# A change to a kernel

A Trainium2 kernel in Tile for eight cores. Each change is traced through the code before it is run; then its result is given, and at the end why.

## The inputs

From the reference program:

~~~python
kernel_name = 'mk_sandwich_d1_jaxref_r8_8942dd'
~~~

The reference program's inputs, by name, type and shape, before any split over the cores:

~~~text
L0_attn_x: bfloat16 [32, 256, 128]
L0_attn_w_qkv: bfloat16 [384, 128]
L0_attn_w_out: bfloat16 [128, 128]
L0_attn_b_out: bfloat16 [128]
L0_attn_random_features: bfloat16 [64, 8]
L0_ffn_wqkv: bfloat16 [2, 128, 1536]
L0_ffn_q_scale: bfloat16 [2, 64]
L0_ffn_k_scale: bfloat16 [2, 64]
L0_ffn_wo: bfloat16 [2, 512, 128]
L0_ffn_ln_g: bfloat16 [2, 128]
L0_ffn_ln_b: bfloat16 [2, 128]
L0_ffn_w1: bfloat16 [2, 128, 682]
L0_ffn_b1: bfloat16 [2, 682]
L0_ffn_w2: bfloat16 [2, 341, 128]
L0_ffn_b2: bfloat16 [2, 128]
~~~

## The kernel

This version passes the check below.

~~~python
import numpy as np
import ml_dtypes
import concourse.bass as bass
from concourse import mybir
BF = mybir.dt.bfloat16
F32 = mybir.dt.float32
AF = mybir.ActivationFunctionType
ALU = mybir.AluOpType
PSUM = bass.MemoryType.PSUM
NEG = -1.0e30
CH = [(0, 128), (128, 128), (256, 85)]
def input_shard_spec():
    return {"L0_attn_x": (("core_a", "core_b", "hbm"), None, None)}
def _consts():
    p = np.arange(128)
    m = np.arange(128)
    I = np.eye(128)
    J = I - 1.0 / 128
    top = (p < 64)[:, None]
    out = {}
    out["ident"] = I
    out["J"] = J
    out["B8"] = (p[:, None] // 8 == m[None] // 8)
    out["NB"] = -0.125 * ((p[:, None] % 32) // 8 == np.arange(256)[None] // 64)
    out["RM"] = 0.125 * ((p[:, None] // 8) % 4 == np.arange(4)[None])
    out["KVM"] = (p[:, None] // 64 == np.arange(16)[None] // 8)
    out["ITOP"] = I * top
    out["IBOT"] = I * ~top
    out["JTOP"] = J * top
    out["JBOT"] = J * ~top
    out["ONESM"] = np.full((128, 128), 1.0 / 128)
    out["IND"] = (p[:, None] // 32 == np.arange(32)[None] // 8)
    out["SEL"] = 0.125 * ((p[:, None] % 32) // 8 == m[None] // 32)
    j = np.arange(128)[:, None]
    q = np.arange(64)[None]
    reg = np.where(j < 64, j >= q, (j - 64) <= q)
    first = np.where(j < 64, False, (j - 64) <= q)
    reg = np.where(reg, 0.0, NEG)
    first = np.where(first, 0.0, NEG)
    out["MASK"] = np.concatenate([first, reg, reg, reg] * 2, axis=1)
    f = (p % 32).astype(np.float64)
    half_idx = 2.0 * f
    inv = 1.0 / 10000.0 ** (half_idx / 64)
    t = np.arange(256)
    fr = inv[:, None] * t[None]
    base = (half_idx + 0.4 * 64) / (1.4 * 64)
    sc = base[:, None] ** ((t[None] - 128) / 32.0)
    out["TCq"] = 8.0 * np.cos(fr) * sc
    out["TSq"] = 8.0 * np.sin(fr) * sc
    out["TCk"] = np.cos(fr) / sc
    out["TSk"] = np.sin(fr) / sc
    return out
def kernel(tc, ins, outs):
    nc = tc.nc
    with nc.allow_low_precision(reason="bf16 intermediates"):
        _body(tc, nc, ins, outs)
def _body(tc, nc, ins, outs):
    out = outs[0]
    cd = _consts()
    early = ["ident", "J", "B8", "NB", "RM", "KVM"]
    late = [k for k in cd if k not in early]
    pools = []
    def pool(name, bufs, **kw):
        cm = tc.tile_pool(name=name, bufs=bufs, **kw)
        pools.append(cm)
        return cm.__enter__()
    cp = pool("const", 1)
    wk = pool("work", 2)
    big = pool("pbig", 2, space=PSUM)
    mid = pool("pmid", 4, space=PSUM)
    def BIG():
        return big.tile([128, 2, 512], F32, name="big", tag="big")
    def MID(dt=F32):
        return mid.tile([128, 512 if dt == F32 else 1024], dt, name="mid", tag="mid")
    x = ins["L0_attn_x"].flatten_outer_dims() if hasattr(ins["L0_attn_x"], "flatten_outer_dims") else ins["L0_attn_x"][:, :, :].rearrange("b n d -> (b n) d")
    xt = []
    for hf in range(2):
        t = cp.tile([128, 4, 128], BF, name=f"xt{hf}")
        nc.sync.dma_start(out=t[:], in_=x[hf * 512:(hf + 1) * 512, :].rearrange("(t p) d -> p t d", p=128))
        xt.append(t)
    C = {}
    def load_consts(names, tag):
        arr = np.concatenate([np.asarray(cd[k], dtype=np.float32) for k in names], axis=1).astype(ml_dtypes.bfloat16)
        d = nc.inline_tensor(arr, name=f"cst_{tag}")
        t = cp.tile([128, arr.shape[1]], BF, name=f"c_{tag}")
        nc.scalar.dma_start(out=t[:], in_=d[:, :])
        o = 0
        for k in names:
            n = cd[k].shape[1]
            C[k] = t[:, o:o + n]
            o += n
    wq_raw = cp.tile([128, 3, 128], BF, name="wq_raw")
    nc.sync.dma_start(out=wq_raw[:], in_=ins["L0_attn_w_qkv"][:, :].rearrange("(t p) d -> p t d", p=128))
    load_consts(early, "early")
    rf_raw = cp.tile([64, 8], BF, name="rf_raw")
    nc.sync.dma_start(out=rf_raw[:], in_=ins["L0_attn_random_features"][:, :])
    wo_raw = cp.tile([128, 128], BF, name="wo_raw")
    nc.sync.dma_start(out=wo_raw[:], in_=ins["L0_attn_w_out"][:, :])
    bo_col = cp.tile([128, 1], BF, name="bo_col")
    nc.sync.dma_start(out=bo_col[:], in_=ins["L0_attn_b_out"][:].rearrange("(p o) -> p o", o=1))
    load_consts(late, "late")
    wqkv = []
    for l in range(2):
        t = wk.tile([128, 1024], BF, name=f"wqk_raw{l}", tag="ef8")
        nc.sync.dma_start(out=t[:], in_=ins["L0_ffn_wqkv"][l][:, 0:1024])
        t2 = cp.tile([128, 512], BF, name=f"wv{l}")
        nc.sync.dma_start(out=t2[:], in_=ins["L0_ffn_wqkv"][l][:, 1024:1536])
        wqkv.append((t, t2))
    wo = cp.tile([128, 2, 4, 128], BF, name="wo")
    for l in range(2):
        nc.scalar.dma_start(out=wo[:, l], in_=ins["L0_ffn_wo"][l].rearrange("(c p) d -> p c d", p=128))
    w1r = cp.tile([128, 2, 682], BF, name="w1r")
    nc.scalar.dma_start(out=w1r[:], in_=ins["L0_ffn_w1"][:, :, :].rearrange("l p f -> p l f"))
    w2 = cp.tile([128, 2, 3, 128], BF, name="w2")
    for l in range(2):
        nc.scalar.dma_start(out=w2[:, l, 0:2, :], in_=ins["L0_ffn_w2"][l, 0:256, :].rearrange("(c p) d -> p c d", p=128))
    nc.scalar.dma_start(out=w2[0:85, :, 2, :], in_=ins["L0_ffn_w2"][:, 256:341, :].rearrange("l p d -> p l d"))
    b1row = cp.tile([1, 2, 682], BF, name="b1row")
    nc.sync.dma_start(out=b1row[:], in_=ins["L0_ffn_b1"][:, :].rearrange("(o l) f -> o l f", o=1))
    qkrow = cp.tile([1, 2, 2, 64], BF, name="qkrow")
    nc.sync.dma_start(out=qkrow[:, 0], in_=ins["L0_ffn_q_scale"][:, :].rearrange("(o l) f -> o l f", o=1))
    nc.sync.dma_start(out=qkrow[:, 1], in_=ins["L0_ffn_k_scale"][:, :].rearrange("(o l) f -> o l f", o=1))
    cols = cp.tile([128, 3, 2], BF, name="cols")
    for i, k in enumerate(["L0_ffn_ln_g", "L0_ffn_ln_b", "L0_ffn_b2"]):
        nc.sync.dma_start(out=cols[:, i, :], in_=ins[k][:, :].rearrange("l (p o) -> p l o", o=1)[:, :, 0])
    one = cp.tile([1, 128], BF, name="one")
    nc.gpsimd.memset(one[:], 1.0)
    onec = cp.tile([128, 1], BF, name="onec")
    nc.gpsimd.memset(onec[:], 1.0)
    eps = cp.tile([128, 3], F32, name="eps")
    nc.gpsimd.memset(eps[:, 0:1], 1e-5)
    nc.gpsimd.memset(eps[:, 1:2], 1e-6)
    nc.gpsimd.memset(eps[:, 2:3], 1e-37)
    E5, E6, ETINY = eps[:, 0:1], eps[:, 1:2], eps[:, 2:3]
    order = {"le": [], "gelu": [], "pre": None}
    def after(a, b, why):
        tc.add_manual_dep(a.ins, b.ins.name, mybir.DependencyInfo(mybir.DependencyClass.NoSync, mybir.DependencyReason.DATA), reason=why)
    def preload():
        p = nc.scalar.preload_act_table_set("natural_log_exp_and_others")
        for g in order["gelu"]:
            after(p, g, "table")
        order["gelu"] = []
        order["pre"] = p
    def act(o, i, f, **kw):
        a = nc.scalar.activation(o, i, f, **kw)
        if f in (AF.Ln, AF.Exp):
            after(a, order["pre"], "table")
            order["le"].append(a)
        elif f == AF.Gelu:
            for b in order["le"]:
                after(a, b, "table")
            order["gelu"].append(a)
        return a
    preload()
    def rsqrt_small(o, var, n):
        lv = wk.tile([128, n], F32, name="lv")
        act(lv[:], var, AF.Ln, bias=E5)
        act(o, lv[:], AF.Exp, scale=-0.5)
    pt = MID(BF)
    for i in range(3):
        nc.tensor.transpose(pt[:, i * 128:(i + 1) * 128], wq_raw[:, i, :], C["ident"])
    WT = cp.tile([128, 3, 128], BF, name="WT")
    nc.vector.tensor_copy(out=WT[:].rearrange("p a b -> p (a b)"), in_=pt[:, 0:384])
    rep = cp.tile([64, 16, 8], BF, name="rep")
    nc.vector.tensor_copy(out=rep[:], in_=rf_raw[:].unsqueeze(1).broadcast_to([64, 16, 8]))
    ps = MID()
    nc.tensor.matmul(ps[:, 0:64], rep[:].rearrange("p a b -> p (a b)"), C["ident"][0:64, 0:64], start=True, stop=True)
    RFb = cp.tile([128, 4, 64], BF, name="RFb")
    RMf = cp.tile([128, 4], F32, name="RMf")
    nc.vector.tensor_copy(out=RMf[:], in_=C["RM"])
    for i in range(4):
        nc.vector.tensor_scalar(out=RFb[:, i, :], in0=ps[:, 0:64], scalar1=RMf[:, i:i + 1], scalar2=None, op0=ALU.mult)
    ps = MID()
    nc.tensor.matmul(ps[:, 0:128], wo_raw[:], C["J"], start=True, stop=True)
    WOc = cp.tile([128, 128], BF, name="WOc")
    nc.vector.tensor_copy(out=WOc[:], in_=ps[:, 0:128])
    ps = MID()
    nc.tensor.matmul(ps[0:1, 0:128], bo_col[:], C["J"], start=True, stop=True)
    bor = cp.tile([1, 128], BF, name="bor")
    nc.vector.tensor_copy(out=bor[:], in_=ps[0:1, 0:128])
    wqk = []
    for l in range(2):
        t = cp.tile([128, 4, 2, 4, 32], BF, name=f"wqk{l}")
        for sg in range(4):
            nc.gpsimd.tensor_copy(out=t[:, sg], in_=wqkv[l][0][:, sg * 256:(sg + 1) * 256].rearrange("p (h e f) -> p e h f", h=4, e=2))
        wqk.append(t)
    ps = MID()
    rep2 = cp.tile([1, 2, 2, 2, 4, 32], BF, name="rep2")
    for l in range(2):
        for s in range(2):
            nc.gpsimd.tensor_copy(out=rep2[:, l, s], in_=qkrow[:, s, l].rearrange("o (e f) -> o e f", e=2).unsqueeze(2).broadcast_to([1, 2, 4, 32]))
    for l in range(2):
        for s in range(2):
            for e in range(2):
                i = (l * 2 + s) * 2 + e
                nc.tensor.matmul(ps[:, i:i + 1], rep2[:, l, s, e].rearrange("o a b -> o (a b)"), one[:, 0:1], start=True, stop=True)
    scl = cp.tile([128, 2, 2, 2, 2], F32, name="scl")
    v = scl[:].rearrange("p l s e n -> p (l s e) n")
    nc.vector.tensor_copy(out=v[:, :, 0], in_=ps[:, 0:8])
    nc.vector.tensor_scalar(out=v[:, :, 1], in0=ps[:, 0:8], scalar1=-1.0, scalar2=None, op0=ALU.mult)
    TAB = {}
    for l in range(2):
        for s in range(2):
            tcs = cp.tile([128, 2, 2, 256], BF, name=f"tab{l}{s}")
            for e in range(2):
                nc.gpsimd.tensor_scalar(out=tcs[:, 0, e, :], in0=C["TCq" if s == 0 else "TCk"], scalar1=scl[:, l, s, e, 0:1], scalar2=None, op0=ALU.mult)
                nc.gpsimd.tensor_scalar(out=tcs[:, 1, e, :], in0=C["TSq" if s == 0 else "TSk"], scalar1=scl[:, l, s, e, e:e + 1], scalar2=None, op0=ALU.mult)
            TAB[l, s] = tcs
    colsf = cp.tile([128, 3, 2], F32, name="colsf")
    nc.vector.tensor_copy(out=colsf[:], in_=cols[:])
    w1 = cp.tile([128, 2, 682], BF, name="w1")
    for l in range(2):
        nc.gpsimd.tensor_scalar(out=w1[:, l], in0=w1r[:, l], scalar1=colsf[:, 0, l:l + 1], scalar2=None, op0=ALU.mult)
    ps = MID()
    for l in range(2):
        for ag in range(2):
            for c, (c0, cn) in enumerate(CH):
                i = (l * 2 + ag) * 3 + c
                f0 = ag * 341 + c0
                nc.tensor.matmul(ps[0:cn, i:i + 1], w1r[:, l, f0:f0 + cn], cols[:, 1, l:l + 1], start=True, stop=False)
                nc.tensor.matmul(ps[0:cn, i:i + 1], b1row[:, l, f0:f0 + cn], one[:, 0:1], start=False, stop=True)
    bias1 = cp.tile([128, 2, 2, 3], F32, name="bias1")
    b1v = bias1[:].rearrange("p l a c -> p (l a) c")
    p1v = ps[:, 0:12].rearrange("p (a c) -> p a c", c=3)
    nc.vector.tensor_copy(out=b1v[:, :, 0:2], in_=p1v[:, :, 0:2])
    nc.vector.tensor_copy(out=b1v[0:85, :, 2:3], in_=p1v[0:85, :, 2:3])
    ps = MID()
    nc.tensor.matmul(ps[0:1, 0:128], cols[:, 2, 1:2], C["J"], start=True, stop=True)
    b2r = cp.tile([1, 128], BF, name="b2r")
    nc.vector.tensor_copy(out=b2r[:], in_=ps[0:1, 0:128])
    w2s = cp.tile([128, 3], F32, name="w2s")
    w2c = cp.tile([128, 3, 128], BF, name="w2c")
    for c, (c0, cn) in enumerate(CH):
        nc.vector.tensor_reduce(out=w2s[0:cn, c:c + 1], in_=w2[0:cn, 1, c, :], axis=mybir.AxisListType.X, op=ALU.add)
        nc.vector.tensor_scalar(out=w2s[0:cn, c:c + 1], in0=w2s[0:cn, c:c + 1], scalar1=1.0 / 128, scalar2=None, op0=ALU.mult)
        nc.vector.tensor_scalar(out=w2c[0:cn, c, :], in0=w2[0:cn, 1, c, :], scalar1=w2s[0:cn, c:c + 1], scalar2=None, op0=ALU.subtract)
    hT = {}
    for hf in range(2):
        for i in range(5):
            t = cp.tile([128, 2, 258], BF, name=f"hT{hf}_{i}")
            nc.gpsimd.memset(t[64:128, :, 0:1], 0.0)
            nc.gpsimd.memset(t[0:64, :, 256:258], 0.0)
            hT[hf, i] = t
    vbuf = {}
    for hf in range(2):
        va = cp.tile([128, 4, 8, 17], BF, name=f"va{hf}")
        nc.gpsimd.memset(va[:, :, :, 16:17], 1.0)
        vbuf["a", hf] = va
        for b in range(2):
            t = cp.tile([128, 2, 4, 2, 32], BF, name=f"kvp{hf}{b}")
            nc.gpsimd.memset(t[:], 0.0)
            vbuf["kv", hf, b] = t
        t = cp.tile([128, 4, 512], BF, name=f"vB{hf}")
        nc.gpsimd.memset(t[0:64, 0, :], 0.0)
        vbuf["B", hf] = t
        for g in range(2):
            t = cp.tile([128, 2, 64 + 512], BF, name=f"kr{hf}{g}")
            nc.gpsimd.memset(t[:, :, 0:64], 0.0)
            vbuf["kr", hf, g] = t
    x1s = {}
    def put_h(dst, src, bias=None):
        s = src.rearrange("p (b t) -> p b t", b=2)
        if bias is None:
            act(dst[0:64, :, 0:256], s[0:64], AF.Copy)
            act(dst[64:128, :, 1:257], s[64:128], AF.Copy)
        else:
            act(dst[0:64, :, 0:256], s[0:64], AF.Identity, bias=bias[0:64])
            act(dst[64:128, :, 1:257], s[64:128], AF.Identity, bias=bias[64:128])
    def ln_stats(src, n=4):
        st = wk.tile([128, n, 6], F32, name="bst")
        mv = wk.tile([128, n, 2], F32, name="mv")
        for t in range(n):
            nc.vector.bn_stats(out=st[:, t, :], in_=src[:, t, :])
            nc.vector.bn_aggr(out=mv[:, t, :], in_=st[:, t, :])
        r = wk.tile([128, n], F32, name="rstd")
        rsqrt_small(r[:], mv[:, :, 1], n)
        return mv, r
    def ln_apply(o, src, mv, r):
        for t in range(4):
            nc.vector.tensor_scalar(out=o[:, t, :], in0=src[:, t, :], scalar1=mv[:, t, 0:1], scalar2=r[:, t:t + 1], op0=ALU.subtract, op1=ALU.mult)
    def transpose4(src):
        pt = MID(BF)
        for t in range(4):
            nc.tensor.transpose(pt[:, t * 128:(t + 1) * 128], src[:, t, :], C["ident"])
        return pt
    def stage_attn(hf):
        xx = xt[hf]
        mv, r = ln_stats(xx)
        xn = wk.tile([128, 4, 128], BF, name="xn", bufs=1)
        ln_apply(xn, xx, mv, r)
        pt = transpose4(xn)
        xnT = wk.tile([128, 512], BF, name="xnT")
        nc.vector.tensor_copy(out=xnT[:], in_=pt[:, 0:512])
        qk = BIG()
        for i in range(2):
            nc.tensor.matmul(qk[:, i, :], WT[:, i, :], xnT[:], start=True, stop=True)
        qkT = wk.tile([128, 2, 512], BF, name="qkT")
        nc.vector.tensor_copy(out=qkT[:], in_=qk[:])
        sq = wk.tile([128, 2, 512], BF, name="sqa", tag="sq")
        act(sq[:], qk[:], AF.Square)
        vps = MID()
        for t in range(4):
            nc.tensor.matmul(vps[:, t * 128:(t + 1) * 128], xnT[:, t * 128:(t + 1) * 128], WT[:, 2, :], start=True, stop=True)
        va = vbuf["a", hf]
        nc.vector.tensor_copy(out=va[:, :, :, 0:16], in_=vps[:].rearrange("p (t a b) -> p t a b", t=4, a=8))
        nps = BIG()
        for i in range(2):
            nc.tensor.matmul(nps[:, i, :], C["B8"], sq[:, i, :], start=True, stop=True)
        lnn = wk.tile([128, 2, 512], F32, name="lnn", tag="lnt", bufs=1)
        act(lnn[:], nps[:], AF.Ln, bias=ETINY)
        nrm = wk.tile([128, 2, 512], BF, name="nrm")
        act(nrm[:], lnn[:], AF.Exp, scale=0.5)
        RF = RFb[:].rearrange("p a b -> p (a b)")
        kp = wk.tile([128, 2, 2, 1024], BF, name="kp", tag="big8")
        for b in range(2):
            for gp in range(2):
                pk = BIG()
                for tl in range(2):
                    for gi in range(2):
                        g = gp * 2 + gi
                        s = slice(32 * g, 32 * g + 32)
                        tk = slice((b * 2 + tl) * 128, (b * 2 + tl + 1) * 128)
                        nc.tensor.matmul(pk[:, gi, tl * 256:(tl + 1) * 256], qkT[s, 1, tk], RF[s], start=True, stop=False, tile_position=(32 * g, 0))
                    for gi in range(2):
                        g = gp * 2 + gi
                        s = slice(32 * g, 32 * g + 32)
                        tk = slice((b * 2 + tl) * 128, (b * 2 + tl + 1) * 128)
                        nc.tensor.matmul(pk[:, gi, tl * 256:(tl + 1) * 256], nrm[s, 1, tk], C["NB"][s], start=False, stop=True, tile_position=(32 * g, 0))
                act(kp[:, b, :, gp * 512:(gp + 1) * 512].rearrange("p t (g f) -> p g t f", g=2), pk[:].rearrange("p g (t f) -> p g t f", t=2), AF.Exp)
        for b in range(2):
            kvps = MID()
            kvv = kvps[:, 0:136].rearrange("p (g r c) -> p g r c", g=4, r=2)
            for p in range(8):
                for tl in range(2):
                    nc.tensor.matmul(kvv[:, p // 2, p % 2, :], kp[:, b, tl, p * 128:(p + 1) * 128], va[:, b * 2 + tl, p, :], start=(tl == 0), stop=(tl == 1))
            kvp = vbuf["kv", hf, b]
            km = C["KVM"].unsqueeze(1).broadcast_to([128, 4, 16])
            for r_ in range(2):
                nc.vector.tensor_tensor(out=kvp[:, 0, :, r_, 16 * r_:16 * r_ + 16], in0=kvv[:, :, r_, 0:16], in1=km, op=ALU.mult)
                nc.vector.tensor_tensor(out=kvp[:, 1, :, r_, 16 * r_:16 * r_ + 16], in0=kvv[:, :, r_, 16:17].broadcast_to([128, 4, 16]), in1=km, op=ALU.mult)
        qp = wk.tile([128, 2, 2, 2, 512], BF, name="qp", tag="ef8")
        for gq in range(2):
            for r_ in range(2):
                pq = BIG()
                for gi in range(2):
                    g = gq * 2 + gi
                    s = slice(32 * g, 32 * g + 32)
                    nc.tensor.matmul(pq[:, gi, :], RF[s, r_ * 128:(r_ + 1) * 128], qkT[s, 0, :], start=True, stop=False, tile_position=(32 * g, 0))
                for gi in range(2):
                    g = gq * 2 + gi
                    s = slice(32 * g, 32 * g + 32)
                    nc.tensor.matmul(pq[:, gi, :], C["NB"][s, r_ * 128:(r_ + 1) * 128], nrm[s, 0, :], start=False, stop=True, tile_position=(32 * g, 0))
                act(qp[:, gq, :, r_, :], pq[:], AF.Exp)
        nd = BIG()
        for b in range(2):
            kvp = vbuf["kv", hf, b]
            for n in range(2):
                for r_ in range(2):
                    for g in range(4):
                        nc.tensor.matmul(nd[32 * g:32 * g + 32, n, b * 256:(b + 1) * 256], kvp[:, n, g, r_, :], qp[:, g // 2, g % 2, r_, b * 256:(b + 1) * 256],
                                         start=(r_ == 0), stop=(r_ == 1), tile_position=(0, 32 * g))
        lnd = wk.tile([128, 512], F32, name="lnd", tag="lnt", bufs=1)
        act(lnd[:], nd[:, 1, :], AF.Ln, bias=E6)
        rden = wk.tile([128, 512], F32, name="rden", tag="f32b")
        act(rden[:], lnd[:], AF.Exp, scale=-1.0)
        oT = wk.tile([128, 512], BF, name="oTa", bufs=1)
        nc.vector.tensor_tensor(out=oT[:], in0=nd[:, 0, :], in1=rden[:], op=ALU.mult)
        aps = MID()
        av = aps[:].rearrange("p (t d) -> p t d", t=4)
        for t in range(4):
            nc.tensor.matmul(av[:, t, :], oT[:, t * 128:(t + 1) * 128], WOc[:], start=True, stop=False)
            nc.tensor.matmul(av[:, t, :], one[:], bor[:], start=False, stop=True)
        mv, r = ln_stats(av)
        x1 = cp.tile([128, 4, 128], F32, name=f"x1_{hf}")
        for t in range(4):
            nc.vector.scalar_tensor_tensor(out=x1[:, t, :], in0=av[:, t, :], scalar=r[:, t:t + 1], in1=xx[:, t, :], op0=ALU.mult, op1=ALU.add)
        x1s[hf] = x1
        mv, r = ln_stats(x1)
        y = wk.tile([128, 4, 128], BF, name="y", bufs=1)
        ln_apply(y, x1, mv, r)
        pt = transpose4(y)
        put_h(hT[hf, 0], pt[:, 0:512])
    def resid(o, h, a, bmat, start=False):
        nc.tensor.matmul(o, a, h[:, :, 0:256], start=start, stop=False)
        nc.tensor.matmul(o, bmat, h[:, :, 1:257], start=False, stop=True)
    def stage_qkv(hf, l):
        h = hT[hf, 2 * l]
        hv = h[:, :, 0:256]
        vA = wk.tile([128, 4, 512], BF, name="vA")
        vB = vbuf["B", hf]
        ef8 = wk.tile([128, 4, 2, 512], BF, name="ef8", tag="ef8")
        efs = []
        ssC = MID()
        for gi in range(4):
            s, g = gi // 2, gi % 2
            ef = BIG()
            for e in range(2):
                wv = wqk[l][:, s * 2 + g, e].rearrange("p h f -> p (h f)")
                nc.tensor.matmul(ef[:, e, :], wv, hv, start=True, stop=True)
            eb = ef8[:, gi]
            act(eb, ef[:], AF.Copy)
            sq = wk.tile([128, 2, 512], BF, name="sq")
            nc.gpsimd.tensor_tensor(out=sq[:], in0=eb, in1=eb, op=ALU.mult)
            for e in range(2):
                nc.tensor.matmul(ssC[32 * gi:32 * gi + 32, :], C["IND"], sq[:, e, :], start=(e == 0), stop=(e == 1), tile_position=(0, 32 * gi))
            efs.append(eb)
        for t in range(4):
            vps = MID()
            nc.tensor.matmul(vps[:], h[:, t // 2, (t % 2) * 128:(t % 2) * 128 + 128], wqkv[l][1][:], start=True, stop=True)
            act(vA[:, t, :], vps[:], AF.Copy)
        nc.sync.dma_start(out=vB[64:128, :, :], in_=vA[0:64, :, :])
        nc.sync.dma_start(out=vB[0:64, 1:4, :], in_=vA[64:128, 0:3, :])
        lns = wk.tile([128, 512], F32, name="lns", tag="f32b")
        act(lns[:], ssC[:], AF.Ln, bias=ETINY)
        nc.vector.tensor_scalar(out=lns[:], in0=lns[:], scalar1=float(np.log(1e-24)), scalar2=None, op0=ALU.max)
        rr = wk.tile([128, 512], BF, name="rr")
        act(rr[:], lns[:], AF.Exp, scale=-0.5)
        A, T = {}, {}
        for gi in range(4):
            s, g = gi // 2, gi % 2
            rB = MID()
            nc.tensor.matmul(rB[:], C["SEL"][32 * gi:32 * gi + 32, :], rr[32 * gi:32 * gi + 32, :], start=True, stop=True, tile_position=(32 * gi, 0))
            qn = wk.tile([128, 2, 512], BF, name="qn")
            nc.vector.tensor_tensor(out=qn[:], in0=efs[gi], in1=rB[:].unsqueeze(1).broadcast_to([128, 2, 512]), op=ALU.mult)
            a = wk.tile([128, 2, 512], BF, name="A", tag=f"A{gi}" if s == 0 else "Ak")
            tt = wk.tile([128, 2, 512], BF, name="T", tag=f"T{gi}" if s == 0 else "Tk")
            for n, dst in ((0, a), (1, tt)):
                tb = TAB[l, s][:, n].unsqueeze(2).broadcast_to([128, 2, 2, 256])
                nc.vector.tensor_tensor(out=dst[:].rearrange("p e (b t) -> p e b t", b=2), in0=qn[:].rearrange("p e (b t) -> p e b t", b=2), in1=tb, op=ALU.mult)
            if s == 1:
                kr = vbuf["kr", hf, g]
                nc.vector.tensor_tensor(out=kr[:, 0, 64:576], in0=a[:, 0], in1=tt[:, 1], op=ALU.add)
                nc.vector.tensor_tensor(out=kr[:, 1, 64:576], in0=a[:, 1], in1=tt[:, 0], op=ALU.add)
            A[gi], T[gi] = a, tt
        return vA, A, T
    def stage_att(hf, l, vA, A, T):
        vB = vbuf["B", hf]
        P = {}
        P8 = wk.tile([128, 4, 2, 512], BF, name="P8", tag="big8")
        den = MID()
        for g in range(2):
            kr = vbuf["kr", hf, g]
            S = [BIG(), BIG()]
            for w in range(8):
                qs = slice(w * 64, w * 64 + 64)
                for n, (e, src) in enumerate(((0, A[g][:, 0]), (0, T[g][:, 1]), (1, A[g][:, 1]), (1, T[g][:, 0]))):
                    for i in range(4):
                        rs = slice(32 * i, 32 * i + 32)
                        nc.tensor.matmul(S[i // 2][:, i % 2, qs], kr[rs, e, w * 64:w * 64 + 128], src[rs, qs], start=(n == 0 and w == 0), stop=False, tile_position=(32 * i, 0), skip_group_check=True)
            for i in range(4):
                nc.tensor.matmul(S[i // 2][:, i % 2, :], C["ident"], C["MASK"], start=False, stop=True, skip_group_check=True)
            for hp in range(2):
                p = P8[:, g * 2 + hp]
                act(p[:], S[hp][:], AF.Exp)
                for i in range(2):
                    P[g * 4 + hp * 2 + i] = p[:, i, :]
        for hd in range(8):
            for w in range(8):
                c0 = 64 * (w % 2)
                nc.tensor.matmul(den[c0:c0 + 64, (w // 2) * 8 + hd:(w // 2) * 8 + hd + 1], P[hd][:, w * 64:w * 64 + 64], onec[:], start=True, stop=True, tile_position=(0, c0))
        rd = wk.tile([128, 2, 16], F32, name="rd")
        nc.vector.reciprocal(out=rd[:].rearrange("p a b -> p (a b)"), in_=den[:, 0:32])
        oT = wk.tile([128, 4, 512], BF, name="oT", bufs=1)
        for tp in range(2):
            ops = BIG()
            for ti in range(2):
                t = tp * 2 + ti
                for hd in range(8):
                    for o in range(2):
                        w = 2 * t + o
                        V = vA if o else vB
                        nc.tensor.matmul(ops[64 * o:64 * o + 64, ti, hd * 64:hd * 64 + 64], P[hd][:, w * 64:w * 64 + 64], V[:, t, hd * 64:hd * 64 + 64], start=True, stop=True, tile_position=(0, 64 * o))
            on = wk.tile([128, 2, 512], BF, name="on")
            nc.vector.tensor_tensor(out=on[:].rearrange("p t (a b) -> p (t a) b", a=8), in0=ops[:].rearrange("p t (a b) -> p (t a) b", a=8), in1=rd[:, tp].unsqueeze(2).broadcast_to([128, 16, 64]), op=ALU.mult)
            pt = MID(BF)
            for ti in range(2):
                for c in range(4):
                    nc.tensor.transpose(pt[:, (ti * 4 + c) * 128:(ti * 4 + c + 1) * 128], on[:, ti, c * 128:(c + 1) * 128], C["ident"])
            nc.vector.tensor_copy(out=oT[:, :, tp * 256:(tp + 1) * 256].rearrange("p c (i t) -> p i c t", i=2), in_=pt[:].rearrange("p (i c t) -> p i c t", i=2, c=4))
        x2 = MID()
        for c in range(4):
            nc.tensor.matmul(x2[:], wo[:, l, c, :], oT[:, c, :], start=(c == 0), stop=False)
        resid(x2[:], hT[hf, 2 * l], C["ITOP"], C["IBOT"])
        put_h(hT[hf, 2 * l + 1], x2[:])
    def stage_ffn(hf, l):
        h = hT[hf, 2 * l + 1]
        hc = MID()
        nc.tensor.matmul(hc[:], C["J"], h[:, :, 0:256], start=True, stop=True)
        sq = wk.tile([128, 512], BF, name="sqh", bufs=1)
        act(sq[:], hc[:], AF.Square)
        vr = MID()
        nc.tensor.matmul(vr[:], C["ONESM"], sq[:], start=True, stop=True)
        lv = wk.tile([128, 512], F32, name="lvh", tag="lnt", bufs=1)
        act(lv[:], vr[:], AF.Ln, bias=E5)
        rs = wk.tile([128, 512], F32, name="rsh", tag="f32b")
        act(rs[:], lv[:], AF.Exp, scale=-0.5)
        hn = wk.tile([128, 512], BF, name="hn")
        nc.vector.tensor_tensor(out=hn[:], in0=hc[:], in1=rs[:], op=ALU.mult)
        return hn
    def stage_ffn2(hf, l, hn):
        h = hT[hf, 2 * l + 1]
        u = wk.tile([128, 3, 512], BF, name="u")
        for c, (c0, cn) in enumerate(CH):
            gps = MID()
            nc.tensor.matmul(gps[0:cn, :], w1[:, l, 341 + c0:341 + c0 + cn], hn[:], start=True, stop=True)
            gg = wk.tile([128, 512], BF, name="gg")
            act(gg[0:cn, :], gps[0:cn, :], AF.Gelu, bias=bias1[0:cn, l, 1, c:c + 1])
            aps = MID()
            nc.tensor.matmul(aps[0:cn, :], w1[:, l, c0:c0 + cn], hn[:], start=True, stop=True)
            nc.vector.scalar_tensor_tensor(out=u[0:cn, c, :], in0=aps[0:cn, :], scalar=bias1[0:cn, l, 0, c:c + 1], in1=gg[0:cn, :], op0=ALU.add, op1=ALU.mult)
        return u
    def stage_ffn3(hf, l, u):
        h = hT[hf, 2 * l + 1]
        o = MID()
        if l == 0:
            for c, (c0, cn) in enumerate(CH):
                nc.tensor.matmul(o[:], w2[0:cn, 0, c, :], u[0:cn, c, :], start=(c == 0), stop=False)
            resid(o[:], h, C["ITOP"], C["IBOT"])
            put_h(hT[hf, 2], o[:], bias=colsf[:, 2, 0:1])
            return None
        ov = o[:].rearrange("p (t d) -> p t d", t=4)
        for t in range(4):
            for c, (c0, cn) in enumerate(CH):
                nc.tensor.matmul(ov[:, t, :], u[0:cn, c, t * 128:(t + 1) * 128], w2c[0:cn, c, :], start=(c == 0), stop=False)
            k0 = (t % 2) * 128
            nc.tensor.matmul(ov[:, t, :], h[:, t // 2, k0:k0 + 128], C["JTOP"], start=False, stop=False)
            nc.tensor.matmul(ov[:, t, :], h[:, t // 2, k0 + 1:k0 + 129], C["JBOT"], start=False, stop=False)
            nc.tensor.matmul(ov[:, t, :], one[:], b2r[:], start=False, stop=True)
        mv, r = ln_stats(ov)
        res = cp.tile([128, 4, 128], BF, name=f"res{hf}")
        for t in range(4):
            nc.vector.scalar_tensor_tensor(out=res[:, t, :], in0=ov[:, t, :], scalar=r[:, t:t + 1], in1=x1s[hf][:, t, :], op0=ALU.mult, op1=ALU.add)
        return res
    of = out[:, :, :].rearrange("b n d -> (b n) d").rearrange("(r hf t p) d -> hf p r t d", r=8, hf=2, t=4)
    for hf in range(2):
        stage_attn(hf)
    for l in range(2):
        st = [stage_qkv(hf, l) for hf in range(2)]
        for hf in range(2):
            stage_att(hf, l, *st[hf])
        hn = [stage_ffn(hf, l) for hf in range(2)]
        u = [stage_ffn2(hf, l, hn[hf]) for hf in range(2)]
        preload()
        for hf in range(2):
            res = stage_ffn3(hf, l, u[hf])
            if l == 1:
                every = wk.tile([128, 8, 512], BF, name="every", tag="ef8")
                with tc.collective(replica_groups=[list(range(8))], shared_outs=[every[:]], sems=1) as cc:
                    (recv,) = cc.sems
                    cc.remote_dma_broadcast_einops(every[:], res[:].rearrange("p t d -> p (t d)"), remote_sem=recv, repeat="R p f -> S p R f")
                    cc.wait_inc(recv, 16, acquire=[every[:]])
                for r in range(8):
                    nc.sync.dma_start(out=of[hf, :, r], in_=every[:, r].rearrange("p (t d) -> p t d", t=4))
    for cm in reversed(pools):
        cm.__exit__(None, None, None)
~~~

## The check

Each version is built for the chip and then run in the instruction-level simulator with its race detector on. The run must end, and the outputs must be finite and agree with the reference within bounds. A version can fail by a data race, a semaphore race, a deadlock, NaN or inf, wrong values, a read of memory that it has not written, or a refusal by the build. The simulator fills memory that was never written with NaN and refuses most reads of bytes that still belong to an earlier tile. Tile gives a tile its slot at its first write; tiles of one tag take their slots in the order in which the code first writes them, while other ready work may be reordered; a deadlock over slots is found when the kernel is built. The race detector takes semaphore waits and drains, with what follows from them, as order. Queue order serves between TensorE's matmuls and transposes, except in the row-tile case below; on another engine it does not order a compute instruction's write after an earlier compute instruction's read, whatever the distance. It also counts as data races, when nothing orders them, two engines on one PSUM bank and 32-partition quadrant, reads included; two matmuls from different row tiles of one tiling mode into one bank and quadrant; and two Pool instructions in which different Q7 cores both read or both write the same 16 partitions, the cores being counted from each operand's start partition. A wait on an engine's compute instruction covers its earlier compute instructions. Most reads of SBUF or PSUM bytes last written under another tensor's name are refused, padding included.

## Change 1, to the kernel above

~~~diff
--- before.py
+++ after.py
@@ -8,6 +8,7 @@
 ALU = mybir.AluOpType
 PSUM = bass.MemoryType.PSUM
 NEG = -1.0e30
+OFFSET = 12
 CH = [(0, 128), (128, 128), (256, 85)]
 def input_shard_spec():
     return {"L0_attn_x": (("core_a", "core_b", "hbm"), None, None)}
@@ -65,7 +66,7 @@
         pools.append(cm)
         return cm.__enter__()
     cp = pool("const", 1)
-    wk = pool("work", 2)
+    wk = pool("work", 1)
     big = pool("pbig", 2, space=PSUM)
     mid = pool("pmid", 4, space=PSUM)
     def BIG():
@@ -101,7 +102,7 @@
     load_consts(late, "late")
     wqkv = []
     for l in range(2):
-        t = wk.tile([128, 1024], BF, name=f"wqk_raw{l}", tag="ef8")
+        t = wk.tile([128, 1024], BF, name=f"wqk_raw{l}", tag=f"ef8_{l}")
         nc.sync.dma_start(out=t[:], in_=ins["L0_ffn_wqkv"][l][:, 0:1024])
         t2 = cp.tile([128, 512], BF, name=f"wv{l}")
         nc.sync.dma_start(out=t2[:], in_=ins["L0_ffn_wqkv"][l][:, 1024:1536])
@@ -152,8 +153,8 @@
             order["gelu"].append(a)
         return a
     preload()
-    def rsqrt_small(o, var, n):
-        lv = wk.tile([128, n], F32, name="lv")
+    def rsqrt_small(hf, o, var, n):
+        lv = wk.tile([128, n], F32, name="lv", tag=f"lv{hf}", bufs=2)
         act(lv[:], var, AF.Ln, bias=E5)
         act(o, lv[:], AF.Exp, scale=-0.5)
     pt = MID(BF)
@@ -258,6 +259,10 @@
             nc.gpsimd.memset(t[:, :, 0:64], 0.0)
             vbuf["kr", hf, g] = t
     x1s = {}
+    B2 = {"sq", "qn", "gg", "on", "Ak", "Tk"}
+    def W(hf, shape, dt, name, tag=None, bufs=None):
+        tag = tag or name
+        return wk.tile(shape, dt, name=name, tag=f"{tag}_{hf}", bufs=2 if tag in B2 else 1)
     def put_h(dst, src, bias=None):
         s = src.rearrange("p (b t) -> p b t", b=2)
         if bias is None:
@@ -266,14 +271,14 @@
         else:
             act(dst[0:64, :, 0:256], s[0:64], AF.Identity, bias=bias[0:64])
             act(dst[64:128, :, 1:257], s[64:128], AF.Identity, bias=bias[64:128])
-    def ln_stats(src, n=4):
-        st = wk.tile([128, n, 6], F32, name="bst")
-        mv = wk.tile([128, n, 2], F32, name="mv")
+    def ln_stats(hf, src, n=4):
+        st = wk.tile([128, n, 6], F32, name="bst", tag=f"bst{hf}", bufs=2)
+        mv = wk.tile([128, n, 2], F32, name="mv", tag=f"mv{hf}", bufs=2)
         for t in range(n):
             nc.vector.bn_stats(out=st[:, t, :], in_=src[:, t, :])
             nc.vector.bn_aggr(out=mv[:, t, :], in_=st[:, t, :])
-        r = wk.tile([128, n], F32, name="rstd")
-        rsqrt_small(r[:], mv[:, :, 1], n)
+        r = wk.tile([128, n], F32, name="rstd", tag=f"rstd{hf}", bufs=2)
+        rsqrt_small(hf, r[:], mv[:, :, 1], n)
         return mv, r
     def ln_apply(o, src, mv, r):
         for t in range(4):
@@ -285,33 +290,36 @@
         return pt
     def stage_attn(hf):
         xx = xt[hf]
-        mv, r = ln_stats(xx)
-        xn = wk.tile([128, 4, 128], BF, name="xn", bufs=1)
+        mv, r = ln_stats(hf, xx)
+        xn = W(hf, [128, 4, 128], BF, name="xn", bufs=1)
         ln_apply(xn, xx, mv, r)
         pt = transpose4(xn)
-        xnT = wk.tile([128, 512], BF, name="xnT")
+        xnT = W(hf, [128, 512], BF, name="xnT")
         nc.vector.tensor_copy(out=xnT[:], in_=pt[:, 0:512])
+        yield
         qk = BIG()
         for i in range(2):
             nc.tensor.matmul(qk[:, i, :], WT[:, i, :], xnT[:], start=True, stop=True)
-        qkT = wk.tile([128, 2, 512], BF, name="qkT")
+        qkT = W(hf, [128, 2, 512], BF, name="qkT")
         nc.vector.tensor_copy(out=qkT[:], in_=qk[:])
-        sq = wk.tile([128, 2, 512], BF, name="sqa", tag="sq")
+        sq = W(hf, [128, 2, 512], BF, name="sqa", tag="sq")
         act(sq[:], qk[:], AF.Square)
         vps = MID()
         for t in range(4):
             nc.tensor.matmul(vps[:, t * 128:(t + 1) * 128], xnT[:, t * 128:(t + 1) * 128], WT[:, 2, :], start=True, stop=True)
         va = vbuf["a", hf]
         nc.vector.tensor_copy(out=va[:, :, :, 0:16], in_=vps[:].rearrange("p (t a b) -> p t a b", t=4, a=8))
+        yield
         nps = BIG()
         for i in range(2):
             nc.tensor.matmul(nps[:, i, :], C["B8"], sq[:, i, :], start=True, stop=True)
-        lnn = wk.tile([128, 2, 512], F32, name="lnn", tag="lnt", bufs=1)
+        lnn = W(hf, [128, 2, 512], F32, name="lnn", tag="lnt", bufs=1)
         act(lnn[:], nps[:], AF.Ln, bias=ETINY)
-        nrm = wk.tile([128, 2, 512], BF, name="nrm")
+        nrm = W(hf, [128, 2, 512], BF, name="nrm")
         act(nrm[:], lnn[:], AF.Exp, scale=0.5)
+        yield
         RF = RFb[:].rearrange("p a b -> p (a b)")
-        kp = wk.tile([128, 2, 2, 1024], BF, name="kp", tag="big8")
+        kp = W(hf, [128, 2, 2, 1024], BF, name="kp", tag="big8")
         for b in range(2):
             for gp in range(2):
                 pk = BIG()
@@ -327,6 +335,7 @@
                         tk = slice((b * 2 + tl) * 128, (b * 2 + tl + 1) * 128)
                         nc.tensor.matmul(pk[:, gi, tl * 256:(tl + 1) * 256], nrm[s, 1, tk], C["NB"][s], start=False, stop=True, tile_position=(32 * g, 0))
                 act(kp[:, b, :, gp * 512:(gp + 1) * 512].rearrange("p t (g f) -> p g t f", g=2), pk[:].rearrange("p g (t f) -> p g t f", t=2), AF.Exp)
+                yield
         for b in range(2):
             kvps = MID()
             kvv = kvps[:, 0:136].rearrange("p (g r c) -> p g r c", g=4, r=2)
@@ -338,7 +347,8 @@
             for r_ in range(2):
                 nc.vector.tensor_tensor(out=kvp[:, 0, :, r_, 16 * r_:16 * r_ + 16], in0=kvv[:, :, r_, 0:16], in1=km, op=ALU.mult)
                 nc.vector.tensor_tensor(out=kvp[:, 1, :, r_, 16 * r_:16 * r_ + 16], in0=kvv[:, :, r_, 16:17].broadcast_to([128, 4, 16]), in1=km, op=ALU.mult)
-        qp = wk.tile([128, 2, 2, 2, 512], BF, name="qp", tag="ef8")
+        yield
+        qp = W(hf, [128, 2, 2, 2, 512], BF, name="qp", tag="ef8")
         for gq in range(2):
             for r_ in range(2):
                 pq = BIG()
@@ -351,6 +361,7 @@
                     s = slice(32 * g, 32 * g + 32)
                     nc.tensor.matmul(pq[:, gi, :], C["NB"][s, r_ * 128:(r_ + 1) * 128], nrm[s, 0, :], start=False, stop=True, tile_position=(32 * g, 0))
                 act(qp[:, gq, :, r_, :], pq[:], AF.Exp)
+                yield
         nd = BIG()
         for b in range(2):
             kvp = vbuf["kv", hf, b]
@@ -359,25 +370,30 @@
                     for g in range(4):
                         nc.tensor.matmul(nd[32 * g:32 * g + 32, n, b * 256:(b + 1) * 256], kvp[:, n, g, r_, :], qp[:, g // 2, g % 2, r_, b * 256:(b + 1) * 256],
                                          start=(r_ == 0), stop=(r_ == 1), tile_position=(0, 32 * g))
-        lnd = wk.tile([128, 512], F32, name="lnd", tag="lnt", bufs=1)
+        yield
+        lnd = W(hf, [128, 512], F32, name="lnd", tag="lnt", bufs=1)
         act(lnd[:], nd[:, 1, :], AF.Ln, bias=E6)
-        rden = wk.tile([128, 512], F32, name="rden", tag="f32b")
+        rden = W(hf, [128, 512], F32, name="rden", tag="f32b")
         act(rden[:], lnd[:], AF.Exp, scale=-1.0)
-        oT = wk.tile([128, 512], BF, name="oTa", bufs=1)
+        oT = W(hf, [128, 512], BF, name="oTa", bufs=1)
         nc.vector.tensor_tensor(out=oT[:], in0=nd[:, 0, :], in1=rden[:], op=ALU.mult)
+        yield
         aps = MID()
         av = aps[:].rearrange("p (t d) -> p t d", t=4)
         for t in range(4):
             nc.tensor.matmul(av[:, t, :], oT[:, t * 128:(t + 1) * 128], WOc[:], start=True, stop=False)
             nc.tensor.matmul(av[:, t, :], one[:], bor[:], start=False, stop=True)
-        mv, r = ln_stats(av)
+        mv, r = ln_stats(hf, av)
+        yield
         x1 = cp.tile([128, 4, 128], F32, name=f"x1_{hf}")
         for t in range(4):
             nc.vector.scalar_tensor_tensor(out=x1[:, t, :], in0=av[:, t, :], scalar=r[:, t:t + 1], in1=xx[:, t, :], op0=ALU.mult, op1=ALU.add)
         x1s[hf] = x1
-        mv, r = ln_stats(x1)
-        y = wk.tile([128, 4, 128], BF, name="y", bufs=1)
+        yield
+        mv, r = ln_stats(hf, x1)
+        y = W(hf, [128, 4, 128], BF, name="y", bufs=1)
         ln_apply(y, x1, mv, r)
+        yield
         pt = transpose4(y)
         put_h(hT[hf, 0], pt[:, 0:512])
     def resid(o, h, a, bmat, start=False):
@@ -386,9 +402,9 @@
     def stage_qkv(hf, l):
         h = hT[hf, 2 * l]
         hv = h[:, :, 0:256]
-        vA = wk.tile([128, 4, 512], BF, name="vA")
+        vA = W(hf, [128, 4, 512], BF, name="vA")
         vB = vbuf["B", hf]
-        ef8 = wk.tile([128, 4, 2, 512], BF, name="ef8", tag="ef8")
+        ef8 = W(hf, [128, 4, 2, 512], BF, name="ef8", tag="ef8")
         efs = []
         ssC = MID()
         for gi in range(4):
@@ -399,31 +415,35 @@
                 nc.tensor.matmul(ef[:, e, :], wv, hv, start=True, stop=True)
             eb = ef8[:, gi]
             act(eb, ef[:], AF.Copy)
-            sq = wk.tile([128, 2, 512], BF, name="sq")
+            sq = W(hf, [128, 2, 512], BF, name="sq")
             nc.gpsimd.tensor_tensor(out=sq[:], in0=eb, in1=eb, op=ALU.mult)
             for e in range(2):
                 nc.tensor.matmul(ssC[32 * gi:32 * gi + 32, :], C["IND"], sq[:, e, :], start=(e == 0), stop=(e == 1), tile_position=(0, 32 * gi))
             efs.append(eb)
+            yield
         for t in range(4):
             vps = MID()
             nc.tensor.matmul(vps[:], h[:, t // 2, (t % 2) * 128:(t % 2) * 128 + 128], wqkv[l][1][:], start=True, stop=True)
             act(vA[:, t, :], vps[:], AF.Copy)
+            if t % 2:
+                yield
         nc.sync.dma_start(out=vB[64:128, :, :], in_=vA[0:64, :, :])
         nc.sync.dma_start(out=vB[0:64, 1:4, :], in_=vA[64:128, 0:3, :])
-        lns = wk.tile([128, 512], F32, name="lns", tag="f32b")
+        lns = W(hf, [128, 512], F32, name="lns", tag="f32b")
         act(lns[:], ssC[:], AF.Ln, bias=ETINY)
         nc.vector.tensor_scalar(out=lns[:], in0=lns[:], scalar1=float(np.log(1e-24)), scalar2=None, op0=ALU.max)
-        rr = wk.tile([128, 512], BF, name="rr")
+        rr = W(hf, [128, 512], BF, name="rr")
         act(rr[:], lns[:], AF.Exp, scale=-0.5)
+        yield
         A, T = {}, {}
         for gi in range(4):
             s, g = gi // 2, gi % 2
             rB = MID()
             nc.tensor.matmul(rB[:], C["SEL"][32 * gi:32 * gi + 32, :], rr[32 * gi:32 * gi + 32, :], start=True, stop=True, tile_position=(32 * gi, 0))
-            qn = wk.tile([128, 2, 512], BF, name="qn")
+            qn = W(hf, [128, 2, 512], BF, name="qn")
             nc.vector.tensor_tensor(out=qn[:], in0=efs[gi], in1=rB[:].unsqueeze(1).broadcast_to([128, 2, 512]), op=ALU.mult)
-            a = wk.tile([128, 2, 512], BF, name="A", tag=f"A{gi}" if s == 0 else "Ak")
-            tt = wk.tile([128, 2, 512], BF, name="T", tag=f"T{gi}" if s == 0 else "Tk")
+            a = W(hf, [128, 2, 512], BF, name="A", tag=f"A{gi}" if s == 0 else "Ak")
+            tt = W(hf, [128, 2, 512], BF, name="T", tag=f"T{gi}" if s == 0 else "Tk")
             for n, dst in ((0, a), (1, tt)):
                 tb = TAB[l, s][:, n].unsqueeze(2).broadcast_to([128, 2, 2, 256])
                 nc.vector.tensor_tensor(out=dst[:].rearrange("p e (b t) -> p e b t", b=2), in0=qn[:].rearrange("p e (b t) -> p e b t", b=2), in1=tb, op=ALU.mult)
@@ -432,11 +452,12 @@
                 nc.vector.tensor_tensor(out=kr[:, 0, 64:576], in0=a[:, 0], in1=tt[:, 1], op=ALU.add)
                 nc.vector.tensor_tensor(out=kr[:, 1, 64:576], in0=a[:, 1], in1=tt[:, 0], op=ALU.add)
             A[gi], T[gi] = a, tt
-        return vA, A, T
+            yield
+        yield from stage_att(hf, l, vA, A, T)
     def stage_att(hf, l, vA, A, T):
         vB = vbuf["B", hf]
         P = {}
-        P8 = wk.tile([128, 4, 2, 512], BF, name="P8", tag="big8")
+        P8 = W(hf, [128, 4, 2, 512], BF, name="P8", tag="big8")
         den = MID()
         for g in range(2):
             kr = vbuf["kr", hf, g]
@@ -454,13 +475,15 @@
                 act(p[:], S[hp][:], AF.Exp)
                 for i in range(2):
                     P[g * 4 + hp * 2 + i] = p[:, i, :]
+                yield
         for hd in range(8):
             for w in range(8):
                 c0 = 64 * (w % 2)
                 nc.tensor.matmul(den[c0:c0 + 64, (w // 2) * 8 + hd:(w // 2) * 8 + hd + 1], P[hd][:, w * 64:w * 64 + 64], onec[:], start=True, stop=True, tile_position=(0, c0))
-        rd = wk.tile([128, 2, 16], F32, name="rd")
+        rd = W(hf, [128, 2, 16], F32, name="rd")
         nc.vector.reciprocal(out=rd[:].rearrange("p a b -> p (a b)"), in_=den[:, 0:32])
-        oT = wk.tile([128, 4, 512], BF, name="oT", bufs=1)
+        yield
+        oT = W(hf, [128, 4, 512], BF, name="oT", bufs=1)
         for tp in range(2):
             ops = BIG()
             for ti in range(2):
@@ -470,54 +493,58 @@
                         w = 2 * t + o
                         V = vA if o else vB
                         nc.tensor.matmul(ops[64 * o:64 * o + 64, ti, hd * 64:hd * 64 + 64], P[hd][:, w * 64:w * 64 + 64], V[:, t, hd * 64:hd * 64 + 64], start=True, stop=True, tile_position=(0, 64 * o))
-            on = wk.tile([128, 2, 512], BF, name="on")
+            on = W(hf, [128, 2, 512], BF, name="on")
             nc.vector.tensor_tensor(out=on[:].rearrange("p t (a b) -> p (t a) b", a=8), in0=ops[:].rearrange("p t (a b) -> p (t a) b", a=8), in1=rd[:, tp].unsqueeze(2).broadcast_to([128, 16, 64]), op=ALU.mult)
+            yield
             pt = MID(BF)
             for ti in range(2):
                 for c in range(4):
                     nc.tensor.transpose(pt[:, (ti * 4 + c) * 128:(ti * 4 + c + 1) * 128], on[:, ti, c * 128:(c + 1) * 128], C["ident"])
             nc.vector.tensor_copy(out=oT[:, :, tp * 256:(tp + 1) * 256].rearrange("p c (i t) -> p i c t", i=2), in_=pt[:].rearrange("p (i c t) -> p i c t", i=2, c=4))
+        yield
         x2 = MID()
         for c in range(4):
             nc.tensor.matmul(x2[:], wo[:, l, c, :], oT[:, c, :], start=(c == 0), stop=False)
         resid(x2[:], hT[hf, 2 * l], C["ITOP"], C["IBOT"])
         put_h(hT[hf, 2 * l + 1], x2[:])
+        yield
     def stage_ffn(hf, l):
         h = hT[hf, 2 * l + 1]
         hc = MID()
         nc.tensor.matmul(hc[:], C["J"], h[:, :, 0:256], start=True, stop=True)
-        sq = wk.tile([128, 512], BF, name="sqh", bufs=1)
+        sq = W(hf, [128, 512], BF, name="sqh", bufs=1)
         act(sq[:], hc[:], AF.Square)
+        yield
         vr = MID()
         nc.tensor.matmul(vr[:], C["ONESM"], sq[:], start=True, stop=True)
-        lv = wk.tile([128, 512], F32, name="lvh", tag="lnt", bufs=1)
+        lv = W(hf, [128, 512], F32, name="lvh", tag="lnt", bufs=1)
         act(lv[:], vr[:], AF.Ln, bias=E5)
-        rs = wk.tile([128, 512], F32, name="rsh", tag="f32b")
+        rs = W(hf, [128, 512], F32, name="rsh", tag="f32b")
         act(rs[:], lv[:], AF.Exp, scale=-0.5)
-        hn = wk.tile([128, 512], BF, name="hn")
+        yield
+        hn = W(hf, [128, 512], BF, name="hn")
         nc.vector.tensor_tensor(out=hn[:], in0=hc[:], in1=rs[:], op=ALU.mult)
-        return hn
-    def stage_ffn2(hf, l, hn):
-        h = hT[hf, 2 * l + 1]
-        u = wk.tile([128, 3, 512], BF, name="u")
+        yield
+        u = W(hf, [128, 3, 512], BF, name="u")
         for c, (c0, cn) in enumerate(CH):
             gps = MID()
             nc.tensor.matmul(gps[0:cn, :], w1[:, l, 341 + c0:341 + c0 + cn], hn[:], start=True, stop=True)
-            gg = wk.tile([128, 512], BF, name="gg")
+            gg = W(hf, [128, 512], BF, name="gg")
             act(gg[0:cn, :], gps[0:cn, :], AF.Gelu, bias=bias1[0:cn, l, 1, c:c + 1])
             aps = MID()
             nc.tensor.matmul(aps[0:cn, :], w1[:, l, c0:c0 + cn], hn[:], start=True, stop=True)
             nc.vector.scalar_tensor_tensor(out=u[0:cn, c, :], in0=aps[0:cn, :], scalar=bias1[0:cn, l, 0, c:c + 1], in1=gg[0:cn, :], op0=ALU.add, op1=ALU.mult)
-        return u
-    def stage_ffn3(hf, l, u):
-        h = hT[hf, 2 * l + 1]
+            yield
+        preload()
+        yield
         o = MID()
         if l == 0:
             for c, (c0, cn) in enumerate(CH):
                 nc.tensor.matmul(o[:], w2[0:cn, 0, c, :], u[0:cn, c, :], start=(c == 0), stop=False)
             resid(o[:], h, C["ITOP"], C["IBOT"])
             put_h(hT[hf, 2], o[:], bias=colsf[:, 2, 0:1])
-            return None
+            yield
+            return
         ov = o[:].rearrange("p (t d) -> p t d", t=4)
         for t in range(4):
             for c, (c0, cn) in enumerate(CH):
@@ -526,30 +553,37 @@
             nc.tensor.matmul(ov[:, t, :], h[:, t // 2, k0:k0 + 128], C["JTOP"], start=False, stop=False)
             nc.tensor.matmul(ov[:, t, :], h[:, t // 2, k0 + 1:k0 + 129], C["JBOT"], start=False, stop=False)
             nc.tensor.matmul(ov[:, t, :], one[:], b2r[:], start=False, stop=True)
-        mv, r = ln_stats(ov)
+        yield
+        mv, r = ln_stats(hf, ov)
         res = cp.tile([128, 4, 128], BF, name=f"res{hf}")
         for t in range(4):
             nc.vector.scalar_tensor_tensor(out=res[:, t, :], in0=ov[:, t, :], scalar=r[:, t:t + 1], in1=x1s[hf][:, t, :], op0=ALU.mult, op1=ALU.add)
-        return res
+        yield
+        every = W(hf, [128, 8, 512], BF, name="every", tag="ef8")
+        with tc.collective(replica_groups=[list(range(8))], shared_outs=[every[:]], sems=1) as cc:
+            (recv,) = cc.sems
+            cc.remote_dma_broadcast_einops(every[:], res[:].rearrange("p t d -> p (t d)"), remote_sem=recv, repeat="R p f -> S p R f")
+            cc.wait_inc(recv, 16, acquire=[every[:]])
+        for r in range(8):
+            nc.sync.dma_start(out=of[hf, :, r], in_=every[:, r].rearrange("p (t d) -> p t d", t=4))
     of = out[:, :, :].rearrange("b n d -> (b n) d").rearrange("(r hf t p) d -> hf p r t d", r=8, hf=2, t=4)
-    for hf in range(2):
-        stage_attn(hf)
-    for l in range(2):
-        st = [stage_qkv(hf, l) for hf in range(2)]
-        for hf in range(2):
-            stage_att(hf, l, *st[hf])
-        hn = [stage_ffn(hf, l) for hf in range(2)]
-        u = [stage_ffn2(hf, l, hn[hf]) for hf in range(2)]
-        preload()
-        for hf in range(2):
-            res = stage_ffn3(hf, l, u[hf])
-            if l == 1:
-                every = wk.tile([128, 8, 512], BF, name="every", tag="ef8")
-                with tc.collective(replica_groups=[list(range(8))], shared_outs=[every[:]], sems=1) as cc:
-                    (recv,) = cc.sems
-                    cc.remote_dma_broadcast_einops(every[:], res[:].rearrange("p t d -> p (t d)"), remote_sem=recv, repeat="R p f -> S p R f")
-                    cc.wait_inc(recv, 16, acquire=[every[:]])
-                for r in range(8):
-                    nc.sync.dma_start(out=of[hf, :, r], in_=every[:, r].rearrange("p (t d) -> p t d", t=4))
+    def stream(hf):
+        yield from stage_attn(hf)
+        for l in range(2):
+            yield from stage_qkv(hf, l)
+            yield from stage_ffn(hf, l)
+    gens = [stream(0), stream(1)]
+    live = [True, True]
+    def step(i):
+        if live[i]:
+            try:
+                next(gens[i])
+            except StopIteration:
+                live[i] = False
+    for _ in range(OFFSET):
+        step(0)
+    while any(live):
+        step(0)
+        step(1)
     for cm in reversed(pools):
         cm.__exit__(None, None, None)
~~~

### Trace

1. The hunks, in order.
 - `OFFSET = 12` is a new constant.
 - Pool `work` goes from 2 to 1 default bufs.
 - The `wqk_raw{l}` tag becomes `ef8_{l}`.
 - `rsqrt_small` and `ln_stats` take `hf`; their small tiles get a tag per half, bufs=2.
 - New helper `W` gives the tag `{tag}_{hf}`, with bufs 2 for `B2 = {"sq","qn","gg","on","Ak","Tk"}` and otherwise 1.
 - `stage_attn`, `stage_qkv`, `stage_att` and `stage_ffn` become generators with yields; `ffn2` and `ffn3` are folded into `stage_ffn`.
 - `preload()` now runs once per stream and layer.
 - The collective moves into the stream.
 - The driver steps stream 0 twelve times, then alternates the streams.

2. Helper `W`: does it honour the `bufs` it is given? The body uses only `bufs=2 if tag in B2 else 1`. A tile such as `xn`, formerly one slot for both halves, now has one slot per half, two in all. A B2 tile, formerly two slots, now has four. Any tag that used the old default of two still has two. So SBUF grows, and the total has to be formed.

3. Work pool, bytes per partition for one half, after the change.
 - lv, bst, mv, rstd at 2 bufs: (32+96+32+32)·2 = 384.
 - xn 1024, xnT 1024, qkT 2048, sq 2·2048 = 4096, lnt 4096 (2·512 fp32), nrm 2048. Running total 14720.
 - big8 8192 (`kp` 2·2·1024 bf16; `P8` equal), ef8 8192 (`qp`, `ef8`, `every`). 31104.
 - f32b 2048, oTa 1024, y 1024, vA 4096, rr 1024. 40320.
 - qn 4096; A0, A1, T0, T1 8192; Ak 4096; Tk 4096; rd 128. 60928.
 - oT 4096, on 4096, sqh 1024, hn 1024, u 3072, gg 2048. 76288.
 Two halves: 152576 bytes. The `wqk_raw` tiles share `ef8_0` and `ef8_1`, so they add nothing.

4. Const pool, unchanged, rounded up to 32 bytes.
 - xt 2048; early constants 660 columns 1344; late 2336 columns 4672; wq_raw 768; rf_raw 32; wo_raw 256; bo_col 32. 9152.
 - wv 2048, wo 2048, w1r 2752, w2 1536, b1row 2752, qkrow 512, cols, one, onec, eps 352. 21152.
 - WT 768, rep 256, RFb 512, RMf 32, WOc 256, bor 256, wqk 4096, rep2 2048, scl 64. 29440.
 - tab 8192, colsf 32, w1 2752, bias1 64, b2r 256, w2s 32, w2c 768. 41536.
 - hT 10·1056 = 10560, va 2176, kvp 4096, vB 8192, kr 9216, x1 4096, res 2048. 81920.

5. Sum: 152576 + 81920 = 234496 bytes, or 229.0 KiB per partition. The Trainium skill's SBUF page gives 224 KiB active, about 208 KiB usable after the descriptor scratch. That is 212992 usable and 229376 physical. The new total is over both, by 21504 and 5120 bytes.

6. Does the same count agree with the kernel that passes? Old work pool: single-slot tags xn, lnt, oTa, y, oT and sqh total 12288 bytes; every other tag has two slots, 105088 bytes; together 117376. With the const pool, 199296 bytes, 194.6 KiB, which fits. The growth is 12288 (single-slot tags doubled) + 22528 (sq, qn, on, Ak, Tk at 2048 and gg at 1024, two more slots each) + 384 (statistics tiles) = 35200. 199296 + 35200 = 234496, so the two counts agree.

7. Could some of this be shared over time? `cp` and `wk` are opened at the top through `pool(...)` and closed only by `for cm in reversed(pools)` at the end. In this kernel slots are shared only among tiles of one tag. Every B2 tag is written in both streams: `sq_0`, `sq_1`, `qn_0`, `qn_1` and so on all exist. Nothing returns space early, so the sum stands.

8. PSUM slots under interleaving. BIG has two slots. Stream 0 holds both `S` tiles at step 29, and the second is released at step 30. Stream 1 runs its step 17 between them (`ln_stats` of `x1`), which needs no BIG. At steps 31/32, stream 1's step 19 needs one `ef`, and `S[0]` is free after its exponential. At stream 1's own steps 29 to 32, stream 0 is at 41 to 44, in `gps`/`aps` and `preload`, with no BIG. Layer 1 pairs 57–60 with 45–48 (single `ef` tiles in 46–48) and with 69–72. The BIG tag does not block.

9. MID has four slots. Held across yields, per stream, is at most one: `ssC` (steps 18–24), `av` (15–16), `hc` (38–40) or `ov` (73–74). Two held in the worst case leave two for transients, whose readers are in the same step. `den` is first written at step 33, where it is also read. No shortage shows here.

10. Table edges: can a Gelu and a preload form a cycle? A Gelu gets edges to `order["le"]`, all traced earlier; an exponential gets one to `order["pre"]`, also earlier; a preload gets edges to earlier Gelus. All edges point backwards. An exponential of one stream traced between the other's Gelu and its preload lacks an edge to that Gelu, which leaves the table order to unseen load placement.

11. New names: `vA`, `A`, `T` are passed by `yield from stage_att(...)`; `h` in the merged `stage_ffn` is `hT[hf, 2*l+1]`, written by `put_h` at the preceding step. `x1s[hf]` is set at step 16 and read at step 74. None is read before it is written.

12. Weighing: the space overrun does not depend on any schedule, and it is met when the pools receive addresses at build, before simulation. The remaining doubt is rounding, or a way of placing pools that the printed lines do not show; the overrun against the usable limit is 21 KiB. The forecast is that the build will refuse the kernel for lack of SBUF.

Verdict before the run: the build refuses it (chance of passing: 5 in 100).

### Result

The version was refused by the build.

~~~text
ValueError: Not enough space for pool "work" with 149 kb per partition, max_allocated=0 in MemoryType.SB. There was 127.84375 kb per partition left
Pool allocated at kernel.py:77
~~~

## Trying a fix

Steps 3 to 5 found this overrun. The message's 149 kb for pool "work" is step 3's 152576 bytes; its 127.84375 kb left is 130912, so 21664 must go. The set `B2` gives six tags a second slot per half, 22528 bytes; one slot each keeps the old two overall.

~~~diff
--- before.py
+++ after.py
@@ -260,8 +260,7 @@
             vbuf["kr", hf, g] = t
     x1s = {}
-    B2 = {"sq", "qn", "gg", "on", "Ak", "Tk"}
-    def W(hf, shape, dt, name, tag=None, bufs=None):
+    def W(hf, shape, dt, name, tag=None, bufs=1):
         tag = tag or name
-        return wk.tile(shape, dt, name=name, tag=f"{tag}_{hf}", bufs=2 if tag in B2 else 1)
+        return wk.tile(shape, dt, name=name, tag=f"{tag}_{hf}", bufs=bufs)
     def put_h(dst, src, bias=None):
         s = src.rearrange("p (b t) -> p b t", b=2)
~~~

Pool "work" falls to 130048 bytes, 127 KiB, leaving 864 bytes free. Within each stream every reader of a `sq`, `qn`, `gg`, `on`, `Ak` or `Tk` tile is written before the tag's next tile, so one slot cannot deadlock. The PSUM slots also cover the interleaving in code order. What remains is the thin margin and whatever the refusal hid, chiefly activation-table order and the earlier first collective; a pass is likely. Chance of passing: 85 in 100.

The patched version passed the check.

The pass confirms that the build's space check now admits the pool, and the check finds no other fault in the patched version; the patched version was not run on a chip. The patch cures the fault. It gives up the second slot in each half for `sq`, `qn`, `gg`, `on`, `Ak` and `Tk`, while the interleaved streams and the per-half tags stay. `W` now obeys its `bufs` argument, though its callers pass only 1 or nothing.

## Why change 1 failed

A pool's size is fixed by its tags: the slots of each tag times its largest tile, whatever the schedule does. All SBUF pools open together must fit the usable space, which the Trainium skill's SBUF page puts at about 208 KiB per partition. Before the change, both halves drew on one set of tags, so a default of two slots served the whole kernel. The change gives each half its own set: the old single-slot tags come to two slots over both halves, and the `B2` and statistics tags to four, so pool `work` grows by 35200 bytes to 152576, which is more than the 130912 that were left.

On a chip. The build refuses this version, so no program exists and nothing reaches a chip.

The trace in hindsight. The verdict and its reason are right. Steps 3 to 7 decide it: the work pool recounts to the byte, and so does the const total of 81920.

Step 2 is false in "Any tag that used the old default of two still has two": lv, bst, mv and rstd went from two slots to four, which steps 3 and 6 do count.

Step 5's overrun of 21504 against the usable space is 21664 by the message, since 212832 bytes, not 212992, were there for the two counted pools.

Step 10's doubt about table order rests on unseen load placement. This build stopped before it could matter, and the lines stand unchanged in the patched version, which passed.

To carry over. When a change splits a pool's tags per stream, multiply every tag's slots by its bytes, add the other open pools, and compare with the usable SBUF of about 208 KiB rather than the 224 KiB physical.
